# A change to a kernel

A Trainium2 kernel in raw Bass. Each change is traced through the code before it is run; then its result is given, and at the end why.

## The inputs

The reference program's inputs, by name, type and shape:

~~~text
x: float32 [16, 512, 256]
ctx_1024: float32 [16, 64, 256]
L0_ffn_w_gate: float32 [704, 256]
L0_ffn_w_up: float32 [704, 256]
L0_ffn_w_down: float32 [256, 704]
~~~

## The kernel

This version passes the check below. Parts that the changes do not touch are left out, as marked.

~~~python
from contextlib import ExitStack
import concourse.bass as bass
from concourse import mybir
ALU = mybir.AluOpType
ACT = mybir.ActivationFunctionType
F32 = mybir.dt.float32
F16 = mybir.dt.float16
BF16 = mybir.dt.bfloat16
I32 = mybir.dt.int32
AX_X = mybir.AxisListType.X
RMAX = bass.bass_isa.ReduceOp.max
P = 128
BLOCK = 16
LN_EPS = 1e-5
SCALE_FLOOR = 1e-12
SIXTH = 1.0 / 6.0
ROUNDER = float(2 ** 22)
ROUNDER_FLOOR = 1.5 * ROUNDER
TIES_DOWN = 1.0 - 2.0 ** -22
EXPONENT_BITS = 0x7F800000
class Place:
    def __init__(self, slot, turn, slots_per_turn, tiles_per_group):
        self.slot, self.turn = slot, turn
        self.per_tile, self.per_group = slots_per_turn, slots_per_turn // tiles_per_group
    def index(self, g):
        return g if self.turn is None else self.turn * self.per_group + g
    def tiles(self, n, each=1, plus=0):
        return self.sum(each * self.per_tile, each * n + plus)
    def groups(self, n, each=1, plus=0):
        return self.sum(each * self.per_group, each * n + plus)
    def sum(self, per_turn, fixed):
        if self.turn is None:
            return fixed
        assert fixed > 0, "a wait's count stays positive"
        return self.turn * per_turn + fixed
def wait(engine, semaphore, count):
    if not isinstance(count, int) or count > 0:
        engine.wait_ge(semaphore, count)
def xattn_fp4_ffn_kernel(nc, x, ctx_in, w_gate, w_up, w_down, out):
    B, S, D = x.shape
    V = ctx_in.shape[1]
    F = w_gate.shape[0]
    TPG = S // P
    TILES = B * TPG
    KC = D // P
    ZB = D // BLOCK
    HB = F // BLOCK
    FC = -(-F // P)
    FP = FC * P
    BANK = 512
    RING = 3
    SLOTS = RING * TPG
    assert TPG == 4 and D == 256 and V == 64 and F % BLOCK == 0 and 2 * F <= 3 * BANK
    FIRST = -11
    LOOP_FROM, TURNS = 5, (TILES - 11 - 5) // SLOTS
    LOOP_TO = LOOP_FROM + SLOTS * TURNS
    LAST = TILES + 1
    with ExitStack() as stack:
        def sb(name, shape, dtype=F32):
            return stack.enter_context(nc.sbuf_tensor(name, shape, dtype))
        def psum(name, words):
            return stack.enter_context(nc.psum_tensor(name, [P, words], F32))
        def sem(name):
            return stack.enter_context(nc.semaphore(name))
        gu_ps = psum("gu_ps", 3 * BANK)
        hT_ps = psum("hT_ps", 2 * BANK)
        down_ps = psum("down_ps", BANK)
# ... lines 68 to 72 left out
        WB = max(w_blocks)
        WF = WB * BLOCK
# ... lines 75 to 193 left out
        x1_ready = sem("x1_ready")
# ... lines 195 to 206 left out
        zT_saved = sem("zT_saved")
# ... lines 208 to 236 left out
        def is_tile(at, n):
            return at.turn is not None or 0 <= n < TILES
        def is_group(at, g):
            return at.turn is not None or 0 <= g < B
        def run(engine, slot_body):
            for s in range(FIRST, LOOP_FROM):
                slot_body(Place(s, None, SLOTS, TPG))
            with engine.Fori(0, TURNS) as turn:
                for s in range(LOOP_FROM, LOOP_FROM + SLOTS):
                    slot_body(Place(s, turn, SLOTS, TPG))
            for s in range(LOOP_TO, LAST + 1):
                slot_body(Place(s, None, SLOTS, TPG))
# ... lines 249 to 260 left out
        def _(sp):
            def load(at, g):
                if g >= RING:
                    wait(sp, x1_ready, at.groups(g - RING + 1))
                b = at.index(g)
                sp.dma_start(x_in[g % RING][:], x[b].rearrange("(p t) d -> p t d", t=TPG)).then_inc(x_loaded[g % RING], 16)
                sp.dma_start(ctx_rows[g % RING][:], ctx_in[b]).then_inc(ctx_loaded[g % RING], 16)
            def store(at, g):
                wait(sp, rows_ready, at.groups(g, TPG, TPG))
                sp.dma_start(out[at.index(g)].rearrange("(p t) d -> p t d", t=TPG),
                             x1[g % RING][:]).then_inc(rows_stored[g % RING], 16)
            flat = Place(0, None, SLOTS, TPG)
            full = F // P * P
            load(flat, 0)
            for n, w in enumerate((w_gate, w_up)):
                sp.dma_start(w_raw[n][:, 0:(FC - 1) * D].rearrange("p (c d) -> p c d", d=D),
                             w[0:full].rearrange("(c p) d -> p c d", p=P)).then_inc(w_loaded[n], 16)
                sp.dma_start(w_raw[n][0:F - full, (FC - 1) * D:FC * D], w[full:F]).then_inc(w_loaded[n], 16)
            sp.dma_start(w_raw[2][:].rearrange("p (c f) -> p c f", f=F),
                         w_down.rearrange("(c p) f -> p c f", p=P)).then_inc(w_loaded[2], 16)
            for g in range(1, 5):
                load(flat, g)
            turns = (B - 5) // RING
            with sp.Fori(0, turns) as turn:
                for g in range(RING):
                    at = Place(0, turn, SLOTS, TPG)
                    store(at, g)
                    load(at, g + 5)
            for g in range(turns * RING, B):
                store(flat, g)
                if g + 5 < B:
                    load(flat, g + 5)
            for b in range(RING):
                sp.wait_ge(rows_stored[b], 16 * len(range(b, B, RING)))
        @block.gpsimd
        def _(pool):
# ... lines 297 to 303 left out
            pool.tensor_copy(ident16[:], ident[:]).then_inc(ident16_ready, 1)
            def norm_factors(at, which, g):
                wait(pool, ln_var_ready[which], at.groups(g, 1, 1))
                wait(pool, xhat_ready if which == 0 else z_ready, at.groups(g))
                pool.tensor_tensor(ln_vareps[:], ln_var[which][:], eps_tile[:],
                                   ALU.add).then_inc(ln_vareps_ready[which], 1)
                wait(pool, ln_vareps_ready[which], at.groups(g, 1, 1))
                pool.tensor_tensor(ln_rstd[which][:], ln_vareps[:], minus_half[:],
                                   ALU.pow).then_inc(ln_rstd_ready[which], 1)
                wait(pool, ln_rstd_ready[which], at.groups(g, 1, 1))
                pool.tensor_tensor(ln_mr[:], ln_sums[which][:, :, 1], ln_rstd[which][:],
                                   ALU.mult).then_inc(ln_mr_ready[which], 1)
                wait(pool, ln_mr_ready[which], at.groups(g, 1, 1))
                pool.tensor_tensor(ln_shift[which][:], ln_mr[:], minus_half[:],
                                   ALU.mult).then_inc(ln_shift_ready[which], 1)
# ... lines 319 to 327 left out
            pool.wait_ge(half_ready, 1)
            def z_over_scale(at, g):
                wait(pool, z_inv_ready, at.groups(g, 1, 1))
                wait(pool, z_sum_ready, at.groups(g, 2))
                pool.tensor_tensor(z_v[:].rearrange("p t (j b) -> p t j b", b=ZB),
                                   z[:].rearrange("p t (j b) -> p t j b", b=ZB),
                                   z_inv[:].unsqueeze(2).broadcast_to((P, TPG, BLOCK, ZB)),
                                   ALU.mult).then_inc(z_v_ready, 1)
# ... lines 336 to 347 left out
            def out_factor(at, n):
                wait(pool, h_exp_ready, at.tiles(n, 1, 1))
                wait(pool, ffn_ready, at.tiles(n - 1))
                pool.tensor_tensor(h_out[n % 2][:], h_exp[n % 2][:], w_exp[:, 2:3], ALU.mult).then_inc(h_out_ready, 1)
            def add_rows(at, n):
                g, t = n // TPG, n % TPG
                wait(pool, ffn_ready, at.tiles(n, 1, 1))
                pool.tensor_tensor(x1[g % RING][:, t, :], ffn[:], x1[g % RING][:, t, :], ALU.add).then_inc(rows_ready, 1)
            def slot(at):
                s = at.slot
                kind = s % TPG
                if s == -10:
                    pool.wait_ge(w_topped, 3)
                    pool.partition_all_reduce(w_alltop[:], w_top[:], P, RMAX).then_inc(w_alltopped, 1)
                if s in (-10, -9, -8):
                    weight_over_scale(s + 10)
                if kind == 2 and is_group(at, (s + 10) // 4):
                    norm_factors(at, 0, (s + 10) // 4)
                if is_tile(at, s):
                    h_over_scale(at, s)
                if is_tile(at, s + 1):
                    gate_times_up(at, s + 1)
                if is_tile(at, s - 2):
                    add_rows(at, s - 2)
                if is_tile(at, s):
                    out_factor(at, s)
                if kind == 0 and is_group(at, (s + 4) // 4):
                    norm_factors(at, 1, (s + 4) // 4)
                if kind == 1 and is_group(at, (s + 3) // 4):
                    z_over_scale(at, (s + 3) // 4)
            run(pool, slot)
        @block.scalar
        def _(act):
            def weight_magnitude(i):
                n = w_blocks[i] * BLOCK
                act.wait_ge(w_v_ready, i + 1)
                wait(act, w_grid_ready, i - 1)
                act.activation(w_mag[i % 2][:, 0:n], w_v[i % 2][:, 0:n], ACT.Abs, scale=ROUNDER).then_inc(w_mag_ready, 1)
            def save_weight(i):
                for u in range(4):
                    hl, c = u // 2, u % 2
                    f = 4 * i + u
                    act.wait_ge(wT_ready, f + 1)
                    src = weight_bank(f)
                    if i < 2:
                        act.activation(by_block(wgu[:, hl, c, i * F:(i + 1) * F], HB),
                                       src[:, 0:F].rearrange("p (b j) -> p j b", j=BLOCK),
                                       ACT.Copy).then_inc(wT_saved, 1)
                    else:
                        act.activation(wd[:, hl, :, c * P:(c + 1) * P],
                                       src[:, 0:FP].rearrange("p (c n) -> p c n", n=P),
                                       ACT.Copy).then_inc(wT_saved, 1)
            def normalise_x(at, g):
                wait(act, ln_shift_ready[0], at.groups(g, 1, 1))
                wait(act, xhatT_ready, at.groups(g, 2, 0))
                for t in range(TPG):
                    last = act.activation(xhat[:, t, :], x_in[g % RING][:, t, :], ACT.Identity,
                                          bias=ln_shift[0][:, t:t + 1], scale=ln_rstd[0][:, t:t + 1])
                last.then_inc(xhat_ready, 1)
            def save_xhatT(at, g, half):
                wait(act, xhatT_ready, at.groups(g, 2, half + 1))
                wait(act, scores_ready, at.groups(g))
                act.activation(xhatT[:, 2 * half:2 * half + 2],
                               att_ps[half][:].rearrange("p (t c n) -> p t c n", t=2, c=KC),
                               ACT.Copy).then_inc(xhatT_saved, 1)
            def save_ctxT(at, g):
                wait(act, ctxT_ready, at.groups(g, 1, 1))
                wait(act, scores_ready, at.groups(g))
                act.activation(ctxT[:], ctxT_view().rearrange("p (c v) -> p c v", c=KC),
                               ACT.Copy).then_inc(ctxT_saved, 1)
            def exps(at, g):
                wait(act, s_diff_ready, at.groups(g, 1, 1))
                wait(act, probsT_ready, at.groups(g))
                wait(act, p_sum_ready, at.groups(g))
                act.activation(probs[:], s_diff[:], ACT.Exp).then_inc(probs_ready, 1)
            def save_probsT(at, g):
                wait(act, probsT_ready, at.groups(g, 1, 1))
                wait(act, mixed_ready, at.groups(g, 2, 0))
                act.activation(probsT[:], att_ps[0][0:V, :].rearrange("v (t n) -> v t n", t=TPG),
                               ACT.Copy).then_inc(probsT_saved, 1)
            def normalise_x1(at, g):
                wait(act, ln_shift_ready[1], at.groups(g, 1, 1))
                wait(act, z_v_ready, at.groups(g))
                wait(act, z_max_ready, at.groups(g))
                for t in range(TPG):
                    last = act.activation(by_block(z[:, t, :], ZB),
                                          x1[g % RING][:, t, :].rearrange("p (b j) -> p j b", j=BLOCK),
                                          ACT.Identity, bias=ln_shift[1][:, t:t + 1],
                                          scale=ln_rstd[1][:, t:t + 1])
                last.then_inc(z_ready, 1)
            def z_magnitude(at, g):
                wait(act, z_v_ready, at.groups(g, 1, 1))
                wait(act, z_grid_ready, at.groups(g, 2))
                act.activation(z_mag[:].rearrange("p t d -> p (t d)"), z_v[:].rearrange("p t d -> p (t d)"), ACT.Abs,
                               scale=ROUNDER).then_inc(z_mag_ready, 1)
            def save_zT(at, g, half):
                wait(act, zT_ready, at.groups(g, 2, half + 1))
                wait(act, up_ready, at.tiles(TPG * (g - 1)))
                act.activation(zT[g % RING][:, 2 * half:2 * half + 2].rearrange("p t h c n -> p (t h c n)"),
                               att_ps[1][:].bitcast(F16), ACT.Copy).then_inc(zT_saved, 1)
            def silu_of_gate(at, n):
                wait(act, gate_ready, at.tiles(n, 1, 1))
                wait(act, h_ready, at.tiles(n))
                act.activation(silu[:], gu_ps[:, 0:F], ACT.Silu, scale=w_exp[:, 0:1]).then_inc(silu_ready, 1)
            def save_up(at, n):
                wait(act, up_ready, at.tiles(n, 1, 1))
                wait(act, h_ready, at.tiles(n))
                act.activation(up[:], gu_ps[:, F:2 * F], ACT.Copy, scale=w_exp[:, 1:2]).then_inc(up_saved, 1)
# ... lines 456 to 460 left out
            def h_magnitude(at, n):
                wait(act, h_v_ready, at.tiles(n, 1, 1))
                wait(act, h_grid_ready, at.tiles(n - 1))
                act.activation(h_mag[n % 2][:], h_v[n % 2][:], ACT.Abs, scale=ROUNDER).then_inc(h_mag_ready, 1)
            def scale_down(at, n):
                wait(act, down_ready, at.tiles(n, 1, 1))
                wait(act, h_out_ready, at.tiles(n, 1, 1))
                wait(act, rows_ready, at.tiles(n))
                act.activation(ffn[:], down_ps[:, 0:D], ACT.Copy, scale=h_out[n % 2][:]).then_inc(ffn_ready, 1)
            def slot(at):
                s = at.slot
                kind = s % TPG
                if s in (-10, -9, -8):
                    weight_magnitude(s + 10)
                if s in (-8, -7, -6):
                    save_weight(s + 8)
                for hl in (0, 1):
                    if is_tile(at, s - 2):
                        save_hT(at, s - 2, hl)
                if kind == 1 and is_group(at, (s + 7) // 4):
                    save_xhatT(at, (s + 7) // 4, 0)
                    save_xhatT(at, (s + 7) // 4, 1)
                if kind == 2 and is_group(at, (s + 2) // 4):
                    z_magnitude(at, (s + 2) // 4)
                if is_tile(at, s + 1):
                    silu_of_gate(at, s + 1)
                    save_up(at, s + 1)
                if kind == 1 and is_group(at, (s + 7) // 4):
                    save_ctxT(at, (s + 7) // 4)
                if kind == 3 and is_group(at, (s + 5) // 4):
                    save_probsT(at, (s + 5) // 4)
                if is_tile(at, s):
                    h_magnitude(at, s)
                if is_tile(at, s - 2):
                    scale_down(at, s - 2)
                if kind == 2 and is_group(at, (s + 2) // 4):
                    save_zT(at, (s + 2) // 4, 0)
                if kind == 2 and is_group(at, (s + 6) // 4):
                    exps(at, (s + 6) // 4)
                if kind == 3 and is_group(at, (s + 1) // 4):
                    save_zT(at, (s + 1) // 4, 1)
                if kind == 3 and is_group(at, (s + 9) // 4):
                    normalise_x(at, (s + 9) // 4)
                if kind == 0 and is_group(at, (s + 4) // 4):
                    normalise_x1(at, (s + 4) // 4)
            run(act, slot)
        @block.vector
        def _(dve):
            def weight_scales():
                for n in (0, 1):
                    dve.memset(w_raw[n][F % P:P, (FC - 1) * D:FC * D], 0.0).then_inc(pads_ready, 1)
                dve.memset(wq_hl[2][:, :, :, F:FP], 0.0).then_inc(pads_ready, 1)
                dve.memset(h_hl[:, :, F:FP], 0.0).then_inc(pads_ready, 1)
                for i in range(3):
                    nb = w_blocks[i]
                    dve.wait_ge(w_loaded[i], 32 if i < 2 else 16)
                    if i < 2:
                        dve.wait_ge(pads_ready, i + 1)
# ... lines 519 to 530 left out
                for i in range(3):
                    nb = w_blocks[i]
                    dve.wait_ge(w_recip, i + 1)
                    dve.tensor_scalar(w_inv[:, i, 0:nb], w_inv[:, i, 0:nb], TIES_DOWN, None,
                                      ALU.mult).then_inc(w_inverted, 1)
            def weight_pair_scales():
                dve.wait_ge(w_alltopped, 1)
                dve.tensor_scalar(w_exp[:].bitcast(I32), w_alltop[:].bitcast(I32), EXPONENT_BITS, None,
                                  ALU.bitwise_and).then_inc(w_exp_ready, 1)
                dve.wait_ge(w_exp_ready, 1)
                dve.reciprocal(w_expinv[:], w_exp[:]).then_inc(w_expinv_ready, 1)
                dve.wait_ge(w_expinv_ready, 1)
                for i in range(3):
                    nb = w_blocks[i]
                    dve.tensor_scalar(w_scale_hi[:, i, 0:nb], w_scale[:, i, 0:nb], w_expinv[:, i:i + 1], None,
                                      ALU.mult).then_inc(w_hi_scaled, 1)
                for i in range(3):
                    nb = w_blocks[i]
                    dve.wait_ge(w_hi_scaled, i + 1)
                    dve.scalar_tensor_tensor(w_scale_lo[:, i, 0:nb], w_scale[:, i, 0:nb], w_expinv[:, i:i + 1],
                                             w_scale_hi[:, i, 0:nb], ALU.mult, ALU.subtract).then_inc(w_lo_scaled, 1)
            def weight_pairs(i):
                n = w_blocks[i] * BLOCK
                chunks = FC if i < 2 else KC
                blocks = w_blocks[i] // chunks
                dve.wait_ge(w_mag_ready, i + 1)
                dve.wait_ge(w_v_ready, i + 1)
                dve.scalar_tensor_tensor(w_sum[:, 0:n], w_mag[i % 2][:, 0:n], ROUNDER_FLOOR, w_v[i % 2][:, 0:n], ALU.max,
                                         ALU.add).then_inc(w_sum_ready, 1)
                dve.wait_ge(w_sum_ready, i + 1)
                dve.scalar_tensor_tensor(w_grid[:, 0:n], w_mag[i % 2][:, 0:n], ROUNDER_FLOOR, w_sum[:, 0:n], ALU.max,
                                         ALU.subtract).then_inc(w_grid_ready, 1)
                dve.wait_ge(w_grid_ready, i + 1)
                dve.wait_ge(w_lo_scaled, i + 1)
                if i == 2:
                    dve.wait_ge(pads_ready, 3)
                for hl, part in enumerate((w_scale_hi, w_scale_lo)):
                    scale = part[:, i, 0:w_blocks[i]].rearrange("p (c b) -> p c b", c=chunks)
                    pair = wq_hl[i][:, hl, :, 0:blocks * BLOCK]
                    last = dve.tensor_tensor(pair.rearrange("p c (j b) -> p c b j", b=blocks),
                                             w_grid[:, 0:n].rearrange("p (c b j) -> p c b j", c=chunks, j=BLOCK),
                                             scale.unsqueeze(3).broadcast_to((P, chunks, blocks, BLOCK)), ALU.mult)
                last.then_inc(w_pair_ready, 1)
            def moments(at, which, g):
                src = x_in[g % RING] if which == 0 else x1[g % RING]
                if which == 0:
                    wait(dve, x_loaded[g % RING], at.sum(16, 16 * (g // RING + 1)))
                else:
                    wait(dve, x1_ready, at.groups(g, 1, 1))
                wait(dve, ln_shift_ready[which], at.groups(g))
                for t in range(TPG):
                    last = dve.bn_stats(ln_stats[:, t, :], src[:, t, :])
                last.then_inc(ln_stats_ready[which], 1)
                count = at.groups(g, 1, 1)
                even, odd = ln_stats[:, :, 0:3], ln_stats[:, :, 3:6]
                wait(dve, ln_stats_ready[which], count)
                dve.tensor_tensor(ln_diff[:], even[:, :, 1], odd[:, :, 1], ALU.subtract).then_inc(ln_diff_ready[which], 1)
                dve.tensor_tensor(ln_sums[which][:], even, odd, ALU.add).then_inc(ln_sums_ready[which], 1)
                wait(dve, ln_diff_ready[which], count)
                dve.scalar_tensor_tensor(ln_between[:], ln_diff[:], 0.25, ln_diff[:], ALU.mult,
                                         ALU.mult).then_inc(ln_between_ready[which], 1)
                wait(dve, ln_between_ready[which], count)
                dve.scalar_tensor_tensor(ln_var[which][:], ln_sums[which][:, :, 2], 1.0 / D, ln_between[:], ALU.mult,
                                         ALU.add).then_inc(ln_var_ready[which], 1)
            def score_max(at, g):
                wait(dve, scores_ready, at.groups(g, 1, 1))
                dve.tensor_reduce(s_max[:], scores_view(), AX_X, ALU.max).then_inc(s_max_ready, 1)
            def score_diff(at, g):
                wait(dve, s_max_ready, at.groups(g, 1, 1))
                wait(dve, probs_ready, at.groups(g))
                dve.tensor_tensor(s_diff[:], scores_view(), s_max[:].unsqueeze(2).broadcast_to((P, TPG, V)),
                                  ALU.subtract).then_inc(s_diff_ready, 1)
            def prob_sum(at, g):
                wait(dve, probs_ready, at.groups(g, 1, 1))
                dve.tensor_reduce(p_sum[:], probs[:], AX_X, ALU.add).then_inc(p_sum_ready, 1)
            def prob_inverse(at, g):
                wait(dve, p_sum_ready, at.groups(g, 1, 1))
                dve.reciprocal(p_inv[:], p_sum[:]).then_inc(p_inv_ready, 1)
            def add_attention(at, g, t):
                wait(dve, mixed_ready, at.groups(g, 2, t // 2 + 1))
                if t == 0:
                    wait(dve, p_inv_ready, at.groups(g, 1, 1))
                    if g >= RING:
                        wait(dve, rows_stored[g % RING], at.sum(16, 16 * (g // RING)))
                last = dve.scalar_tensor_tensor(x1[g % RING][:, t, :], att_ps[t // 2][:, (t % 2) * D:(t % 2 + 1) * D],
                                                p_inv[:, t:t + 1], x_in[g % RING][:, t, :], ALU.mult, ALU.add)
                if t == TPG - 1:
                    last.then_inc(x1_ready, 1)
            def z_block_max(at, g):
                wait(dve, z_ready, at.groups(g, 1, 1))
                dve.tensor_reduce(z_max[:], z[:].rearrange("p t (j b) -> p t b j", b=ZB), AX_X, ALU.max,
                                  apply_absolute_value=True).then_inc(z_max_ready, 1)
            def z_block_scale(at, g):
                wait(dve, z_max_ready, at.groups(g, 1, 1))
                dve.tensor_scalar(z_scale[:], z_max[:], SIXTH, SCALE_FLOOR, ALU.mult,
                                  ALU.max).then_inc(z_scale_ready, 1)
            def z_block_inverse(at, g):
                wait(dve, z_scale_ready, at.groups(g, 1, 1))
                wait(dve, z_v_ready, at.groups(g))
                dve.reciprocal(z_inv[:], z_scale[:]).then_inc(z_inv_ready, 1)
            def z_scale_high(at, g):
                wait(dve, z_scale_ready, at.groups(g, 1, 1))
                dve.tensor_copy(z_scale_hi[:], z_scale[:]).then_inc(z_hi_scale_ready, 1)
            def z_scale_low(at, g):
                wait(dve, z_hi_scale_ready, at.groups(g, 1, 1))
                dve.tensor_tensor(z_scale_lo[:], z_scale[:], z_scale_hi[:], ALU.subtract).then_inc(z_lo_scale_ready, 1)
            def z_round(at, g, half):
                two = slice(2 * half, 2 * half + 2)
                wait(dve, z_mag_ready, at.groups(g, 1, 1))
                dve.scalar_tensor_tensor(z_sum[:, two, :], z_mag[:, two, :], ROUNDER_FLOOR, z_v[:, two, :], ALU.max,
                                         ALU.add).then_inc(z_sum_ready, 1)
                wait(dve, z_sum_ready, at.groups(g, 2, half + 1))
                dve.scalar_tensor_tensor(z_grid[:, two, :], z_mag[:, two, :], ROUNDER_FLOOR, z_sum[:, two, :], ALU.max,
                                         ALU.subtract).then_inc(z_grid_ready, 1)
            def z_pairs(at, g, half):
                two = slice(2 * half, 2 * half + 2)
                wait(dve, z_grid_ready, at.groups(g, 2, half + 1))
                wait(dve, z_lo_scale_ready, at.groups(g, 1, 1))
                wait(dve, zT_ready, at.groups(g, 2, half - 1))
                for hl, part in enumerate((z_scale_hi, z_scale_lo)):
                    last = dve.tensor_tensor(z_hl[:, two, hl, :].rearrange("p t (j b) -> p t j b", b=ZB),
                                             z_grid[:, two, :].rearrange("p t (j b) -> p t j b", b=ZB),
                                             part[:, two, :].unsqueeze(2).broadcast_to((P, 2, BLOCK, ZB)), ALU.mult)
                last.then_inc(z_pair_ready, 1)
            def h_block_max(at, n):
                wait(dve, h_ready, at.tiles(n, 1, 1))
                dve.tensor_reduce(h_max[:], h[n % 2][:].rearrange("p (j b) -> p b j", b=HB), AX_X, ALU.max,
                                  apply_absolute_value=True).then_inc(h_max_ready, 1)
            def h_block_scale(at, n):
                wait(dve, h_max_ready, at.tiles(n, 1, 1))
                dve.tensor_scalar(h_scale[n % 2][:], h_max[:], SIXTH, SCALE_FLOOR, ALU.mult,
                                  ALU.max).then_inc(h_scale_ready, 1)
# ... lines 663 to 665 left out
            def h_row_top(at, n):
                dve.tensor_reduce(h_top[:], h_scale[n % 2][:], AX_X, ALU.max).then_inc(h_top_ready, 1)
            def h_row_exponent(at, n):
                wait(dve, h_top_ready, at.tiles(n, 1, 1))
                wait(dve, h_out_ready, at.tiles(n - 1))
                dve.tensor_scalar(h_exp[n % 2][:].bitcast(I32), h_top[:].bitcast(I32), EXPONENT_BITS, None,
                                  ALU.bitwise_and).then_inc(h_exp_ready, 1)
            def h_row_exponent_inverse(at, n):
                wait(dve, h_exp_ready, at.tiles(n, 1, 1))
                dve.reciprocal(h_expinv[:], h_exp[n % 2][:]).then_inc(h_expinv_ready, 1)
            def h_scale_high(at, n):
                wait(dve, h_expinv_ready, at.tiles(n, 1, 1))
                dve.tensor_scalar(h_scale_hi[n % 2][:], h_scale[n % 2][:], h_expinv[:], None,
                                  ALU.mult).then_inc(h_hi_scale_ready, 1)
            def h_scale_low(at, n):
                wait(dve, h_hi_scale_ready, at.tiles(n, 1, 1))
                dve.scalar_tensor_tensor(h_scale_lo[n % 2][:], h_scale[n % 2][:], h_expinv[:],
                                         h_scale_hi[n % 2][:], ALU.mult, ALU.subtract).then_inc(h_lo_scale_ready, 1)
            def h_round_up(at, n):
                wait(dve, h_mag_ready, at.tiles(n, 1, 1))
                dve.scalar_tensor_tensor(h_sum[:], h_mag[n % 2][:], ROUNDER_FLOOR, h_v[n % 2][:], ALU.max,
                                         ALU.add).then_inc(h_sum_ready, 1)
# ... lines 688 to 691 left out
            def h_pair(at, n, hl):
                if hl == 0:
                    wait(dve, h_grid_ready, at.tiles(n, 1, 1))
                    if n == 0:
                        dve.wait_ge(pads_ready, 4)
                else:
                    wait(dve, h_lo_scale_ready, at.tiles(n, 1, 1))
                wait(dve, hT_ready, at.tiles(n, 2, hl - 1))
                part = h_scale_lo if hl else h_scale_hi
                dve.tensor_tensor(by_block(h_hl[:, hl, 0:F], HB), by_block(h_grid[:], HB),
                                  part[n % 2][:].unsqueeze(1).broadcast_to((P, BLOCK, HB)),
                                  ALU.mult).then_inc(h_lo_ready if hl else h_hi_ready, 1)
            def slot(at):
                s = at.slot
                kind = s % TPG
                now, before = is_tile(at, s), is_tile(at, s - 1)
                adding = kind == 0 and is_group(at, (s + 4) // 4)
                scaling = kind == 1 and is_group(at, (s + 3) // 4)
                if kind == 1 and is_group(at, (s + 11) // 4) and s < 0:
                    moments(at, 0, (s + 11) // 4)
                if s == FIRST:
                    weight_scales()
                if s == -10:
                    weight_pair_scales()
                if s in (-9, -8, -7):
                    weight_pairs(s + 9)
                if now:
                    h_block_max(at, s)
                if before:
                    h_round_up(at, s - 1)
                if now:
                    h_block_scale(at, s)
                if before:
                    h_round_back(at, s - 1)
                if now:
                    h_block_inverse(at, s)
                if before:
                    h_pair(at, s - 1, 0)
                if now:
                    h_row_top(at, s)
                if before:
                    h_pair(at, s - 1, 1)
                if kind == 2 and is_group(at, (s + 2) // 4):
                    z_round(at, (s + 2) // 4, 0)
                    z_pairs(at, (s + 2) // 4, 0)
                if kind == 3 and is_group(at, (s + 1) // 4):
                    z_round(at, (s + 1) // 4, 1)
                    z_pairs(at, (s + 1) // 4, 1)
                if kind == 3 and is_group(at, (s + 5) // 4):
                    prob_sum(at, (s + 5) // 4)
                if scaling:
                    z_block_max(at, (s + 3) // 4)
                if adding:
                    add_attention(at, (s + 4) // 4, 0)
                if now:
                    h_row_exponent(at, s)
                if adding:
                    add_attention(at, (s + 4) // 4, 1)
                if scaling:
                    z_block_scale(at, (s + 3) // 4)
                if kind == 3 and is_group(at, (s + 5) // 4):
                    prob_inverse(at, (s + 5) // 4)
                if now:
                    h_row_exponent_inverse(at, s)
                if adding:
                    add_attention(at, (s + 4) // 4, 2)
                if scaling:
                    z_block_inverse(at, (s + 3) // 4)
                if kind == 2 and is_group(at, (s + 6) // 4):
                    score_max(at, (s + 6) // 4)
                if now:
                    h_scale_high(at, s)
                if adding:
                    add_attention(at, (s + 4) // 4, 3)
                if scaling:
                    z_scale_high(at, (s + 3) // 4)
                if kind == 2 and is_group(at, (s + 6) // 4):
                    score_diff(at, (s + 6) // 4)
                if now:
                    h_scale_low(at, s)
                if scaling:
                    z_scale_low(at, (s + 3) // 4)
                if adding:
                    moments(at, 1, (s + 4) // 4)
                if kind == 1 and is_group(at, (s + 11) // 4) and s >= 0:
                    moments(at, 0, (s + 11) // 4)
            run(dve, slot)
        @block.tensor
        def _(pe):
            def transpose_weight(i):
                pe.wait_ge(w_pair_ready, i + 1)
                for u in range(4):
                    hl, c = u // 2, u % 2
                    f = 4 * i + u
                    wait(pe, wT_saved, f - 4)
                    for m in range(FC):
                        src = wq_hl[i][:, hl, m, c * P:(c + 1) * P] if i < 2 else wq_hl[i][:, hl, c, m * P:(m + 1) * P]
                        last = pe.transpose(weight_bank(f)[:, m * P:(m + 1) * P], src, ident16[:])
                    last.then_inc(wT_ready, 1)
            def transpose_xhat(at, g, half):
                wait(pe, xhat_ready, at.groups(g, 1, 1))
                wait(pe, x1_ready, at.groups(g))
                for t in (0, 1):
                    for c in range(KC):
                        o = (t * KC + c) * P
                        last = pe.transpose(att_ps[half][:, o:o + P], xhat[:, 2 * half + t, c * P:(c + 1) * P], ident[:])
                last.then_inc(xhatT_ready, 1)
            def await_ctx(at, g):
                wait(pe, ctx_loaded[g % RING], at.sum(16, 16 * (g // RING + 1)))
                wait(pe, xhatT_saved, at.groups(g, 2, 2))
            def transpose_ctx(at, g):
                for c in range(KC):
                    last = pe.transpose(ctxT_view()[:, c * V:(c + 1) * V], ctx_rows[g % RING][:, c * P:(c + 1) * P],
                                        ident[0:V, 0:V])
                last.then_inc(ctxT_ready, 1)
            def score(at, g):
                wait(pe, ctxT_saved, at.groups(g, 1, 1))
                wait(pe, xhatT_saved, at.groups(g, 2, 2))
                for t in range(TPG):
                    for c in range(KC):
                        last = pe.matmul(scores_view()[:, t, :], xhatT[:, t, c, :], ctxT[:, c, :],
                                         start=(c == 0), stop=(c == KC - 1))
                last.then_inc(scores_ready, 1)
            def transpose_probs(at, g):
                wait_apart(pe, probs_ready, at.groups(g, 1, 1))
                for t in range(TPG):
                    last = pe.transpose(att_ps[0][0:V, t * P:(t + 1) * P], probs[:, t, :], ident[:])
                last.then_inc(probsT_ready, 1)
            def mix(at, g, half):
                if half == 0:
                    wait(pe, probsT_saved, at.groups(g, 1, 1))
                else:
                    wait(pe, zT_saved, at.groups(g, 2))
                for t in (0, 1):
                    last = pe.matmul(att_ps[half][:, t * D:(t + 1) * D], probsT[:, 2 * half + t, :],
                                     ctx_rows[g % RING][:], start=True, stop=True)
                last.then_inc(mixed_ready, 1)
            def transpose_z(at, g, half):
                wait(pe, z_pair_ready, at.groups(g, 2, half + 1))
                if half == 0:
                    wait(pe, x1_ready, at.groups(g, 1, 1))
                else:
                    wait(pe, zT_saved, at.groups(g, 2, 1))
                for t in (0, 1):
                    for hl in (0, 1):
                        for c in range(KC):
                            o = ((t * 2 + hl) * KC + c) * P
                            last = pe.transpose(att_ps[1][:].bitcast(F16)[:, o:o + P],
                                                z_hl[:, 2 * half + t, hl, c * P:(c + 1) * P], ident16[:])
                last.then_inc(zT_ready, 1)
            PAIRS = ((0, 0), (0, 1), (1, 0))
            def gate_and_up(at, n):
                g, t = n // TPG, n % TPG
                wait(pe, zT_saved, at.groups(g, 2, t // 2 + 1))
                for bank in range(3):
                    lo, hi = bank * BANK, min((bank + 1) * BANK, 2 * F)
                    wait(pe, silu_ready if bank == 0 else up_saved, at.tiles(n))
                    for k, (c, (a, b)) in enumerate([(c, p) for c in range(KC) for p in PAIRS]):
                        last = pe.matmul(gu_ps[:, lo:hi], zT[g % RING][:, t, a, c, :], wgu[:, b, c, lo:hi],
# ... lines 851 to 854 left out
            def transpose_h(at, n, hl):
                wait(pe, h_lo_ready if hl else h_hi_ready, at.tiles(n, 1, 1))
                wait(pe, hT_saved, at.tiles(n, 2, hl - 1))
                for c in range(FC):
                    last = pe.transpose(hT_bank(hl)[:, c * P:(c + 1) * P], h_hl[:, hl, c * P:(c + 1) * P], ident16[:])
                last.then_inc(hT_ready, 1)
# ... lines 861 to 863 left out
                for a, b in PAIRS:
                    wait(pe, hT_saved, at.tiles(n, 2, a + 1))
                    for c in range(FC):
                        last = pe.matmul(down_ps[:, 0:D], hT[n % 2][:, a, c, :], wd[:, b, c, :],
                                         start=(k == 0), stop=(k == 3 * FC - 1))
                        k += 1
                last.then_inc(down_ready, 1)
            def slot(at):
                s = at.slot
                kind = s % TPG
                if s == FIRST:
                    pe.wait_ge(ident_ready, 1)
                if s == -9:
                    pe.wait_ge(ident16_ready, 1)
                if s in (-9, -8, -7):
                    transpose_weight(s + 9)
                if s == -1:
                    pe.wait_ge(wT_saved, 12)
                if is_tile(at, s + 1):
                    gate_and_up(at, s + 1)
                if kind == 3 and is_group(at, (s + 5) // 4):
                    transpose_probs(at, (s + 5) // 4)
                if kind == 1 and is_group(at, (s + 7) // 4):
                    await_ctx(at, (s + 7) // 4)
                if is_tile(at, s - 2):
                    down(at, s - 2)
                if kind == 1 and is_group(at, (s + 7) // 4):
                    transpose_ctx(at, (s + 7) // 4)
                if is_tile(at, s - 1):
                    transpose_h(at, s - 1, 0)
                    transpose_h(at, s - 1, 1)
                if kind == 1 and is_group(at, (s + 7) // 4):
                    score(at, (s + 7) // 4)
                if kind == 2 and is_group(at, (s + 2) // 4):
                    transpose_z(at, (s + 2) // 4, 0)
                if kind == 3 and is_group(at, (s + 1) // 4):
                    transpose_z(at, (s + 1) // 4, 1)
                if kind == 3 and is_group(at, (s + 5) // 4):
                    mix(at, (s + 5) // 4, 0)
                    mix(at, (s + 5) // 4, 1)
                if kind == 0 and is_group(at, (s + 8) // 4):
                    transpose_xhat(at, (s + 8) // 4, 0)
                    transpose_xhat(at, (s + 8) // 4, 1)
            run(pe, slot)
_INS = ['x', 'ctx_1024', 'L0_ffn_w_gate', 'L0_ffn_w_up', 'L0_ffn_w_down']
_OUTS = [((16, 512, 256), 'float32')]
def kernel(**inputs):
    import numpy as _np
    import concourse.bacc as _bacc
    from concourse import mybir as _mybir
    from concourse.bass_utils import run_bass_kernel_spmd as _run
    nc = _bacc.Bacc("TRN2", target_bir_lowering=False, num_devices=1)
    arrays, args = {}, []
    for name in _INS:
        a = _np.ascontiguousarray(inputs[name])
        arrays[f"in_{name}_dram"] = a
        args.append(nc.dram_tensor(f"in_{name}_dram", a.shape, _mybir.dt.from_np(a.dtype), kind="ExternalInput").ap())
    for i, (shape, dtype) in enumerate(_OUTS):
        dt = _mybir.dt.from_np(_np.dtype(dtype))
        args.append(nc.dram_tensor(f"out_{i}_dram", shape, dt, kind="ExternalOutput").ap())
# ... lines 924 to 927 left out
~~~

## The check

Each version is built for the chip and then run in the instruction-level simulator with its race detector on. The run must end, and the outputs must be finite and agree with the reference within bounds. A version can fail by a data race, a semaphore race, a deadlock, NaN or inf, wrong values, a read of memory that it has not written, or a refusal by the build. The simulator fills memory that was never written with NaN and refuses most reads of bytes that still belong to an earlier tile.

## Change 1, to the kernel above

~~~diff
--- before.py
+++ after.py
@@ -51,8 +51,8 @@
     RING = 3
     SLOTS = RING * TPG
     assert TPG == 4 and D == 256 and V == 64 and F % BLOCK == 0 and 2 * F <= 3 * BANK
-    FIRST = -11
-    LOOP_FROM, TURNS = 5, (TILES - 11 - 5) // SLOTS
+    FIRST = -12
+    LOOP_FROM, TURNS = 4, (TILES - 12 - 4) // SLOTS
     LOOP_TO = LOOP_FROM + SLOTS * TURNS
     LAST = TILES + 1
     with ExitStack() as stack:
@@ -361,8 +361,6 @@
                     pool.partition_all_reduce(w_alltop[:], w_top[:], P, RMAX).then_inc(w_alltopped, 1)
                 if s in (-10, -9, -8):
                     weight_over_scale(s + 10)
-                if kind == 2 and is_group(at, (s + 10) // 4):
-                    norm_factors(at, 0, (s + 10) // 4)
                 if is_tile(at, s):
                     h_over_scale(at, s)
                 if is_tile(at, s + 1):
@@ -371,10 +369,12 @@
                     add_rows(at, s - 2)
                 if is_tile(at, s):
                     out_factor(at, s)
+                if kind == 1 and is_group(at, (s + 11) // 4):
+                    norm_factors(at, 0, (s + 11) // 4)
+                if kind == 3 and is_group(at, (s + 5) // 4):
+                    norm_factors(at, 1, (s + 5) // 4)
                 if kind == 0 and is_group(at, (s + 4) // 4):
-                    norm_factors(at, 1, (s + 4) // 4)
-                if kind == 1 and is_group(at, (s + 3) // 4):
-                    z_over_scale(at, (s + 3) // 4)
+                    z_over_scale(at, (s + 4) // 4)
             run(pool, slot)
         @block.scalar
         def _(act):
@@ -477,32 +477,32 @@
                 for hl in (0, 1):
                     if is_tile(at, s - 2):
                         save_hT(at, s - 2, hl)
+                if kind == 0 and is_group(at, (s + 8) // 4):
+                    save_xhatT(at, (s + 8) // 4, 0)
+                    save_xhatT(at, (s + 8) // 4, 1)
+                if kind == 0 and is_group(at, (s + 4) // 4):
+                    normalise_x1(at, (s + 4) // 4)
+                if kind == 1 and is_group(at, (s + 3) // 4):
+                    z_magnitude(at, (s + 3) // 4)
                 if kind == 1 and is_group(at, (s + 7) // 4):
-                    save_xhatT(at, (s + 7) // 4, 0)
-                    save_xhatT(at, (s + 7) // 4, 1)
-                if kind == 2 and is_group(at, (s + 2) // 4):
-                    z_magnitude(at, (s + 2) // 4)
+                    exps(at, (s + 7) // 4)
+                if kind == 2 and is_group(at, (s + 6) // 4):
+                    save_probsT(at, (s + 6) // 4)
+                if kind == 3 and is_group(at, (s + 9) // 4):
+                    normalise_x(at, (s + 9) // 4)
                 if is_tile(at, s + 1):
                     silu_of_gate(at, s + 1)
                     save_up(at, s + 1)
-                if kind == 1 and is_group(at, (s + 7) // 4):
-                    save_ctxT(at, (s + 7) // 4)
-                if kind == 3 and is_group(at, (s + 5) // 4):
-                    save_probsT(at, (s + 5) // 4)
+                if kind == 0 and is_group(at, (s + 8) // 4):
+                    save_ctxT(at, (s + 8) // 4)
+                if kind == 2 and is_group(at, (s + 2) // 4):
+                    save_zT(at, (s + 2) // 4, 0)
                 if is_tile(at, s):
                     h_magnitude(at, s)
                 if is_tile(at, s - 2):
                     scale_down(at, s - 2)
-                if kind == 2 and is_group(at, (s + 2) // 4):
-                    save_zT(at, (s + 2) // 4, 0)
-                if kind == 2 and is_group(at, (s + 6) // 4):
-                    exps(at, (s + 6) // 4)
                 if kind == 3 and is_group(at, (s + 1) // 4):
                     save_zT(at, (s + 1) // 4, 1)
-                if kind == 3 and is_group(at, (s + 9) // 4):
-                    normalise_x(at, (s + 9) // 4)
-                if kind == 0 and is_group(at, (s + 4) // 4):
-                    normalise_x1(at, (s + 4) // 4)
             run(act, slot)
         @block.vector
         def _(dve):
@@ -705,20 +705,24 @@
                 s = at.slot
                 kind = s % TPG
                 now, before = is_tile(at, s), is_tile(at, s - 1)
-                adding = kind == 0 and is_group(at, (s + 4) // 4)
-                scaling = kind == 1 and is_group(at, (s + 3) // 4)
-                if kind == 1 and is_group(at, (s + 11) // 4) and s < 0:
-                    moments(at, 0, (s + 11) // 4)
+                scaling = kind == 0 and is_group(at, (s + 4) // 4)
+                adding = kind == 3 and is_group(at, (s + 5) // 4)
+                if kind == 0 and is_group(at, (s + 12) // 4) and s < 0:
+                    moments(at, 0, (s + 12) // 4)
                 if s == FIRST:
                     weight_scales()
                 if s == -10:
                     weight_pair_scales()
-                if s in (-9, -8, -7):
-                    weight_pairs(s + 9)
+                if s in (-10, -9, -8):
+                    weight_pairs(s + 10)
                 if now:
                     h_block_max(at, s)
+                if kind == 1 and is_group(at, (s + 7) // 4):
+                    score_max(at, (s + 7) // 4)
                 if before:
                     h_round_up(at, s - 1)
+                if kind == 1 and is_group(at, (s + 7) // 4):
+                    score_diff(at, (s + 7) // 4)
                 if now:
                     h_block_scale(at, s)
                 if before:
@@ -731,50 +735,46 @@
                     h_row_top(at, s)
                 if before:
                     h_pair(at, s - 1, 1)
+                if kind == 1 and is_group(at, (s + 3) // 4):
+                    z_round(at, (s + 3) // 4, 0)
+                    z_pairs(at, (s + 3) // 4, 0)
                 if kind == 2 and is_group(at, (s + 2) // 4):
-                    z_round(at, (s + 2) // 4, 0)
-                    z_pairs(at, (s + 2) // 4, 0)
-                if kind == 3 and is_group(at, (s + 1) // 4):
-                    z_round(at, (s + 1) // 4, 1)
-                    z_pairs(at, (s + 1) // 4, 1)
-                if kind == 3 and is_group(at, (s + 5) // 4):
-                    prob_sum(at, (s + 5) // 4)
+                    z_round(at, (s + 2) // 4, 1)
+                    z_pairs(at, (s + 2) // 4, 1)
+                if kind == 2 and is_group(at, (s + 6) // 4):
+                    prob_sum(at, (s + 6) // 4)
                 if scaling:
-                    z_block_max(at, (s + 3) // 4)
+                    z_block_max(at, (s + 4) // 4)
                 if adding:
-                    add_attention(at, (s + 4) // 4, 0)
+                    add_attention(at, (s + 5) // 4, 0)
                 if now:
                     h_row_exponent(at, s)
                 if adding:
-                    add_attention(at, (s + 4) // 4, 1)
+                    add_attention(at, (s + 5) // 4, 1)
                 if scaling:
-                    z_block_scale(at, (s + 3) // 4)
-                if kind == 3 and is_group(at, (s + 5) // 4):
-                    prob_inverse(at, (s + 5) // 4)
+                    z_block_scale(at, (s + 4) // 4)
+                if kind == 2 and is_group(at, (s + 6) // 4):
+                    prob_inverse(at, (s + 6) // 4)
                 if now:
                     h_row_exponent_inverse(at, s)
                 if adding:
-                    add_attention(at, (s + 4) // 4, 2)
+                    add_attention(at, (s + 5) // 4, 2)
                 if scaling:
-                    z_block_inverse(at, (s + 3) // 4)
-                if kind == 2 and is_group(at, (s + 6) // 4):
-                    score_max(at, (s + 6) // 4)
+                    z_block_inverse(at, (s + 4) // 4)
                 if now:
                     h_scale_high(at, s)
                 if adding:
-                    add_attention(at, (s + 4) // 4, 3)
+                    add_attention(at, (s + 5) // 4, 3)
                 if scaling:
-                    z_scale_high(at, (s + 3) // 4)
-                if kind == 2 and is_group(at, (s + 6) // 4):
-                    score_diff(at, (s + 6) // 4)
+                    z_scale_high(at, (s + 4) // 4)
                 if now:
                     h_scale_low(at, s)
                 if scaling:
-                    z_scale_low(at, (s + 3) // 4)
+                    z_scale_low(at, (s + 4) // 4)
                 if adding:
-                    moments(at, 1, (s + 4) // 4)
-                if kind == 1 and is_group(at, (s + 11) // 4) and s >= 0:
-                    moments(at, 0, (s + 11) // 4)
+                    moments(at, 1, (s + 5) // 4)
+                if kind == 0 and is_group(at, (s + 12) // 4) and s >= 0:
+                    moments(at, 0, (s + 12) // 4)
             run(dve, slot)
         @block.tensor
         def _(pe):
@@ -790,7 +790,10 @@
                     last.then_inc(wT_ready, 1)
             def transpose_xhat(at, g, half):
                 wait(pe, xhat_ready, at.groups(g, 1, 1))
-                wait(pe, x1_ready, at.groups(g))
+                if half == 0:
+                    wait(pe, x1_ready, at.groups(g))
+                else:
+                    wait(pe, zT_saved, at.groups(g - 1, 2))
                 for t in (0, 1):
                     for c in range(KC):
                         o = (t * KC + c) * P
@@ -821,17 +824,18 @@
                 if half == 0:
                     wait(pe, probsT_saved, at.groups(g, 1, 1))
                 else:
-                    wait(pe, zT_saved, at.groups(g, 2))
+                    wait(pe, zT_saved, at.groups(g, 2, -1))
                 for t in (0, 1):
                     last = pe.matmul(att_ps[half][:, t * D:(t + 1) * D], probsT[:, 2 * half + t, :],
                                      ctx_rows[g % RING][:], start=True, stop=True)
                 last.then_inc(mixed_ready, 1)
             def transpose_z(at, g, half):
                 wait(pe, z_pair_ready, at.groups(g, 2, half + 1))
-                if half == 0:
+                if half == 0 or (at.turn is None and g == B - 1):
                     wait(pe, x1_ready, at.groups(g, 1, 1))
+                    wait(pe, zT_saved, at.groups(g, 2, half))
                 else:
-                    wait(pe, zT_saved, at.groups(g, 2, 1))
+                    wait(pe, x1_ready, at.groups(g, 1, 2))
                 for t in (0, 1):
                     for hl in (0, 1):
                         for c in range(KC):
@@ -873,37 +877,37 @@
                 kind = s % TPG
                 if s == FIRST:
                     pe.wait_ge(ident_ready, 1)
-                if s == -9:
+                if s == -10:
                     pe.wait_ge(ident16_ready, 1)
-                if s in (-9, -8, -7):
-                    transpose_weight(s + 9)
+                if s in (-10, -9, -8):
+                    transpose_weight(s + 10)
                 if s == -1:
                     pe.wait_ge(wT_saved, 12)
                 if is_tile(at, s + 1):
                     gate_and_up(at, s + 1)
-                if kind == 3 and is_group(at, (s + 5) // 4):
-                    transpose_probs(at, (s + 5) // 4)
-                if kind == 1 and is_group(at, (s + 7) // 4):
-                    await_ctx(at, (s + 7) // 4)
+                if kind == 2 and is_group(at, (s + 2) // 4):
+                    transpose_z(at, (s + 2) // 4, 0)
+                if kind == 0 and is_group(at, (s + 8) // 4):
+                    await_ctx(at, (s + 8) // 4)
                 if is_tile(at, s - 2):
                     down(at, s - 2)
-                if kind == 1 and is_group(at, (s + 7) // 4):
-                    transpose_ctx(at, (s + 7) // 4)
+                if kind == 0 and is_group(at, (s + 8) // 4):
+                    transpose_ctx(at, (s + 8) // 4)
                 if is_tile(at, s - 1):
                     transpose_h(at, s - 1, 0)
                     transpose_h(at, s - 1, 1)
+                if kind == 0 and is_group(at, (s + 8) // 4):
+                    score(at, (s + 8) // 4)
                 if kind == 1 and is_group(at, (s + 7) // 4):
-                    score(at, (s + 7) // 4)
-                if kind == 2 and is_group(at, (s + 2) // 4):
-                    transpose_z(at, (s + 2) // 4, 0)
+                    transpose_probs(at, (s + 7) // 4)
+                if kind == 2 and is_group(at, (s + 6) // 4):
+                    mix(at, (s + 6) // 4, 0)
+                    mix(at, (s + 6) // 4, 1)
                 if kind == 3 and is_group(at, (s + 1) // 4):
                     transpose_z(at, (s + 1) // 4, 1)
-                if kind == 3 and is_group(at, (s + 5) // 4):
-                    mix(at, (s + 5) // 4, 0)
-                    mix(at, (s + 5) // 4, 1)
-                if kind == 0 and is_group(at, (s + 8) // 4):
-                    transpose_xhat(at, (s + 8) // 4, 0)
-                    transpose_xhat(at, (s + 8) // 4, 1)
+                if kind == 3 and is_group(at, (s + 9) // 4):
+                    transpose_xhat(at, (s + 9) // 4, 0)
+                    transpose_xhat(at, (s + 9) // 4, 1)
             run(pe, slot)
 _INS = ['x', 'ctx_1024', 'L0_ffn_w_gate', 'L0_ffn_w_up', 'L0_ffn_w_down']
 _OUTS = [((16, 512, 256), 'float32')]
~~~

### Trace

1. The diff, hunk by hunk.
 - Constants: `FIRST` -11 to -12, `LOOP_FROM` 5 to 4, and `TURNS` follows.
 - Pool slot: `norm_factors` 0 moves to kind 1, `norm_factors` 1 to kind 3 and `z_over_scale` to kind 0 (`ln_*`, `z_v`).
 - ACT slot: `save_xhatT` and `save_ctxT` move to kind 0, `exps` and `z_magnitude` to kind 1, `save_probsT` to kind 2. `normalise_x`, `normalise_x1` and `save_zT` 0 move within their slots. The two weight lines above the hunk stay.
 - DVE slot: `moments` 0 moves to kind 0, scores to kind 1, attention to kind 3, z work one slot earlier, `weight_pairs` to (-10, -9, -8).
 - PE `transpose_xhat`, `mix`, `transpose_z`: new waits on `x1_ready` and `zT_saved`, guarding `att_ps`.
 - PE slot: `transpose_weight` moves to (-10, -9, -8), the `ident16_ready` wait to -10, and the attention work one to two slots earlier.

2. Loop constants. B = 16 and S = 512 give TILES = 64 and SLOTS = 12. TURNS = (64 - 16) // 12 = 4, so LOOP_TO = 4 + 48 = 52 and LAST = 65. The loop body covers slots 4..15, the last turn 40..51. Could the loop reach a group past 15? At slot 48, `moments(at, 0, (s + 12) // 4)` takes group 15; at 51, `normalise_x` takes (51 + 9) // 4 = 15. Both are inside B. Could a count be non-positive under `assert fixed > 0`? The smallest new ones are `at.groups(g, 2, -1)` at slot 6, with g = 3, giving 5, and `at.groups(g - 1, 2)` at slot 7, with g = 4, giving 6. Both are positive.

3. `att_ps` in a steady trip, group g. PE slot 4g-2 runs `transpose_z(g, 0)` into `att_ps[1]`, then `mix(g+1, 0)` and `mix(g+1, 1)`. Does the mix overwrite unsaved z? `wait(pe, zT_saved, at.groups(g, 2, -1))` with g+1 asks for 2g+1, which is `save_zT(g, 0)`. Closed. In slot 4g-1, `transpose_z(g, 1)` writes the same bank and waits `at.groups(g, 1, 2)`, that is `x1_ready` g+2, so `add_attention(g+1)` has read the mix. Closed. `transpose_xhat(g+2, 1)` then waits `zT_saved` 2(g+1), which is both halves of g. Closed.

4. The last group: `transpose_z(15, 1)` falls in slot 59, a flat slot, and `at.turn is None and g == B - 1` selects `x1_ready` 16 and `zT_saved` 31. `add_attention` supplies 16 groups and `save_zT(15, 0)` supplies the 31st. A wait on 17 is avoided.

5. SP against the earlier `moments`. `load` g+5 follows `store` g, which needs `rows_ready` up to tile 4g+3, added in Pool slot 4g+5. `moments` 0 of g+5 is in DVE slot 4g+8. For g = 0, that is rows in slot 5 and moments of group 5 in slot 8. DVE does not reach its wait on `x_loaded` ahead of the work that the store needs.

6. The weight prologue on PE. `if s in (-10, -9, -8): transpose_weight(s + 10)` puts i = 0 in slot -10, i = 1 in -9 and i = 2 in -8. Each `f = 4 * i + u` does `wait(pe, wT_saved, f - 4)`:
 - i = 0: f = 0..3, no wait;
 - i = 1: f = 4..7, waits none, 1, 2, 3;
 - i = 2: f = 8..11, waits 4, 5, 6, 7.
 The only printed increments of `wT_saved` are the two branches of `save_weight`, four per call.

7. The same prologue on ACT, whose schedule is unchanged: `if s in (-8, -7, -6): save_weight(s + 8)`. Slot -8 makes `wT_saved` 4 and slot -7 makes it 8. Is this still in step with PE one slot earlier? For i = 1, PE slot -9 waits for at most 3. ACT slot -8 supplies these after `weight_magnitude(2)`, which asks `w_grid_ready` 1 and `w_v_ready` 3. DVE makes the former in `weight_pairs(0)`, without PE. Nothing printed there needs PE to be past slot -9.

8. PE then finishes slot -9. Kind is -9 % 4 = 3 and (s + 9) // 4 = 0, so `transpose_xhat(at, 0, 0)` and half 1 run there. They need `xhat_ready` 1 from `normalise_x(0)` in ACT slot -9, which precedes ACT slot -8. `xhatT_ready` becomes 2.

9. ACT slot -8 in full: `weight_magnitude(2)`, `save_weight(0)` (`wT_saved` = 4), then kind 0 with (s + 8) // 4 = 0: both `save_xhatT(0, ...)`, which are satisfied by step 8. `normalise_x1` would be group -1 and is skipped; tiles are negative. Next is `save_ctxT(at, 0)`, whose first line is `wait(act, ctxT_ready, at.groups(g, 1, 1))`, that is `ctxT_ready` 1. `save_weight(1)` is in slot -7, behind this wait on the same in-order ACT stream.

10. PE slot -8 in full: first `transpose_weight(2)`. u = 0 waits `wT_saved` 4 and passes. u = 1, f = 9, waits `wT_saved` 5. Only after all four does the slot reach `await_ctx(0)` and `transpose_ctx(at, 0)`, which is what increments `ctxT_ready`.

11. Does another instruction break this? PE needs `wT_saved` 5, which comes from the first activation of `save_weight(1)` in ACT slot -7. ACT stands at `ctxT_ready` 1 in slot -8. `ctxT_ready` is incremented only in `transpose_ctx`, which PE holds behind f = 9. The Trainium skill's overview says each engine has its own instruction stream and that the engines synchronize through semaphores. Its PSUM page allows TensorE to pull weight loads ahead but keeps matmuls in program order, so the later transpose cannot run past the blocked one. The two engines form a closed cycle.

12. Was the cycle present before the change? There, `transpose_weight(2)` and `transpose_ctx(0)` were both in PE slot -7. ACT slot -7 began with `save_weight(1)`, giving 8 ahead of `save_ctxT(0)`. The old order had no cycle; moving `save_ctxT(0)` from slot -7 to -8 put it ahead of `save_weight(1)`.

13. Remaining places. `norm_factors(at, 0, 0)` in Pool slot -11 follows DVE `moments` in slot -12, with waits intact. `w_pair_ready` needs `weight_pair_scales` first, and DVE slot -10 keeps that order. The bodies of `weight_bank`, `weight_over_scale` and `wait_apart` are left out, so bank sharing between the weight transposes and the earlier xhat transposes cannot be settled here.

14. Weighing: the new `att_ps` waits close, and the loop counts are in range. The cycle of steps 9 to 11 involves only printed waits with fixed counts in flat slots, before any output tile, and is met on every schedule. An earlier race on unseen bank placement is only possible. The forecast is a hang, with PE at `wT_saved` 5 and ACT at `ctxT_ready` 1.

Verdict before the run: it deadlocks (chance of passing: 3 in 100).

### Result

The version deadlocked.

~~~text
DeadlockException: Deadlock detected!
simulate(): machine quiescent with 60 timeline(s) still parked — deadlock:
  core 0 I-1793: parked on SemWait { wait: SyncWait { sync_type: semaphore, id: 157, ant_name: Some("scores_ready"), wait_mode: sem_ge_imm, wait_value: Some(1), wait_reg: None }, receive_overhead_ns: 7 }
  core 0 I-214: parked on SemWait { wait: SyncWait { sync_type: semaphore, id: 143, ant_name: Some("ln2_var_ready"), wait_mode: sem_ge_imm, wait_value: Some(1), wait_reg: None }, receive_overhead_ns: 35 }
  core 0 I-3208: parked on SemWait { wait: SyncWait { sync_type: semaphore, id: 133, ant_name: Some("wT_saved"), wait_mode: sem_ge_imm, wait_value: Some(5), wait_reg: None }, receive_overhead_ns: 29 }
[cut]
~~~

## Trying a fix

Step 11 names the fault: `wT_saved` at 5 under I-3208 is PE's f = 9 wait; `scores_ready` 1 and `ln2_var_ready` 1 are consequences, and the cut list prints no `ctxT_ready`. `save_weight` must move one slot earlier, as `transpose_weight` did, restoring `save_weight(1)` ahead of `save_ctxT(0)`.

~~~diff
--- before.py
+++ after.py
@@ -473,6 +473,6 @@
                 if s in (-10, -9, -8):
                     weight_magnitude(s + 10)
-                if s in (-8, -7, -6):
-                    save_weight(s + 8)
+                if s in (-9, -8, -7):
+                    save_weight(s + 9)
                 for hl in (0, 1):
                     if is_tile(at, s - 2):
~~~

ACT slot -8 now raises `wT_saved` to 8 before `save_ctxT(0)`, so PE passes f = 8 to 11 and reaches `transpose_ctx(0)`. The new early wait, `save_weight(0)` in slot -9, needs PE slot -10 and DVE `weight_pairs(0)`, whose `w_mag_ready` 1 comes from ACT slot -10. No new cycle follows. Bank sharing in the left-out `weight_bank`, `ctxT_view` and `scores_view`, or a race hidden in the steady trip, remains the risk; the printed waits there close, so a pass is likelier. Chance of passing: 83 in 100.

The patched version passed the check.

The pass confirms the cycle: with `save_weight(1)` in ACT slot -8, the patched version ends with correct outputs, though it was not run on a chip. The patch cures the fault and keeps every move of the change; it gives up only the later place of the weight saves. "must move" is too strong: `transpose_weight` back in slots -9 to -7 would also break this cycle, but undo part of the change.

## Why change 1 failed

An in-order engine cannot reach an increment behind a wait that depends on it. The rule follows from the code's waits; before the change, `save_weight(1)` stood ahead of `save_ctxT(0)` in ACT slot -7 and protected these lines. A chip would hang too (not run): the Trainium skill's page on debugging hangs names unsatisfiable semaphore waits as a cause.

The trace in hindsight. The forecast was right, and steps 9 to 11 decided it.

Step 2 is false where it says "The smallest new ones are" 5 and 6. In the loop `transpose_z` adds smaller counts: `at.groups(g, 2, half)` at slot 6, with g = 2 and half 0, gives 4, and `at.groups(g, 1, 2)` at slot 7, with g = 2, gives 4. All stay positive, so the conclusion holds.

Step 13 left bank sharing open because `weight_bank` is left out. The deadlock does not settle that, but the patched version, which keeps the other moves, passed the check.

To carry over. When work on in-order engines is moved, follow each affected wait to its increment on the other engine. Then check, within a slot and from slot to slot, that no engine meets a wait ahead of an increment of its own that must come before that wait can be met.
